# A change to a kernel

A Trainium2 kernel in Tile. Each change is traced through the code before it is run; then its result is given, and at the end why.

## The inputs

From the reference program:

~~~python
kernel_name = 'mk_gnn_preln_d4_gnn_r8_f90d67'
~~~

The reference program's inputs, by name, type and shape:

~~~text
x: float32 [6250, 128]
src: int32 [100000]
dst: int32 [100000]
edge_type_32: int32 [100000]
edge_weight1: float32 [100000, 1]
L0_gnn_W_fuse: float32 [128, 256]
L0_gnn_b_fuse: float32 [128]
L0_gnn_W_in: float32 [128, 128]
L0_gnn_b_in: float32 [128]
L0_gnn_complex_weight: float32 [65, 2]
L0_gnn_alpha: float32 []
L0_gnn_gamma: float32 [128]
L0_gnn_beta: float32 [128]
L1_gnn_weight: float32 [8, 128, 128]
L1_gnn_w_comp: float32 [32, 8]
L1_gnn_bias_param: float32 [128]
L2_gnn_W_gat: float32 [128, 128]
L2_gnn_att_src: float32 [8, 16]
L2_gnn_att_dst: float32 [8, 16]
L2_gnn_b_gat: float32 [128]
L2_gnn_W1: float32 [128, 512]
L2_gnn_b1: float32 [512]
L2_gnn_W2: float32 [512, 128]
L2_gnn_b2: float32 [128]
L2_gnn_ln1_g: float32 [128]
L2_gnn_ln1_b: float32 [128]
L2_gnn_ln2_g: float32 [128]
L2_gnn_ln2_b: float32 [128]
~~~

## The kernel

This version passes the check below. Parts that the changes do not touch are left out, as marked.

~~~python
from contextlib import ExitStack
import numpy as np
import concourse.bass as bass
import concourse.tile as tile
from concourse import mybir
from concourse._compat import with_exitstack
from concourse.masks import make_identity
F32 = mybir.dt.float32
I32 = mybir.dt.int32
BF16 = mybir.dt.bfloat16
F16 = mybir.dt.float16
AF = mybir.ActivationFunctionType
OP = mybir.AluOpType
# ... lines 14 to 16 left out
N = 6250
D = 128
E = 100000
P = 125
W = N // P
EC = E // P
CH = 128
# ... lines 24 to 29 left out
H = 8
# ... lines 31 to 33 left out
NF = D // 2 + 1
D0 = D + 8
SW = D + H
K_STEPS = 10
# ... lines 38 to 42 left out
FW = 49
FN = FP * FW
GN = 4
GW = FP // GN
NG = FW * GW
GB = (NG + 127) // 128
# ... lines 49 to 53 left out
HB = 8
EP = 125
LL = 782
LP = 128
HALO = 40
LK = LL + HALO
LT = 16
RW = D + 2 * H
# ... lines 62 to 68 left out
GD = 4
GS = 7
GL = 14
DW = 40
TW = FW - DW
LE = 145
E0 = E - LP * LE
LC = 5
# ... lines 77 to 79 left out
def general(ctx: ExitStack, tc: tile.TileContext, a: dict, out: bass.AP, ident):
    nc = tc.nc
    TT, TS, STT = nc.vector.tensor_tensor, nc.vector.tensor_scalar, nc.vector.scalar_tensor_tensor
    const = ctx.enter_context(tc.tile_pool(name="gconst", bufs=1))
    dram = ctx.enter_context(tc.tile_pool(name="gdram", bufs=1, space=bass.MemoryType.DRAM))
    def row_bcast(src, n, parts=P):
# ... lines 86 to 92 left out
    def nodes(table):
        return table.rearrange("(w p) d -> p w d", p=P)
# ... lines 95 to 112 left out
        STT(dst, z, NEG_SLOPE, z, op0=OP.mult, op1=OP.max)
# ... lines 114 to 120 left out
    def gather(tile_, table, idx, k):
        nc.gpsimd.indirect_dma_start(
            out=tile_, out_offset=None, in_=table,
            in_offset=bass.IndirectOffsetOnAxis(ap=idx[:, k:k + 1], axis=0))
# ... lines 125 to 131 left out
    def put_at(acc, win, part, op=OP.add):
        at = acc[:, bass.ds(win, 1), :].rearrange("p o d -> p (o d)")
        TT(at, at, part, op)
    def aggregate(acc, table, idx, width, weight=None, tag=""):
        wins = Windows()
        with tc.tile_pool(name=f"rows{tag}", bufs=12) as rp, tc.tile_pool(name=f"hot{tag}", bufs=6) as hp, \
# ... lines 138 to 140 left out
                rows = rp.tile([CH, width], F32, name="rows")
                gather(rows, table, idx, k)
                ps = ap.tile([P, width], F32, name="part")
# ... lines 144 to 146 left out
        ps = pp.tile([D, n, P], F32, name=f"{name}_ps")
# ... lines 148 to 177 left out
    lp = early.enter_context(tc.tile_pool(name="l0", bufs=1))
# ... lines 179 to 182 left out
    with tc.tile_pool(name="sort", bufs=1) as sp, tc.tile_pool(name="sort2", bufs=2) as sp2, \
# ... lines 184 to 187 left out
        for key in ("dst", "src", "edge_type_32"):
# ... lines 189 to 208 left out
        TS(win, dst_f, float(P), None, op0=OP.is_ge)
# ... lines 210 to 224 left out
        before = sp.tile([P, P], F32, name="before")
        nc.gpsimd.memset(before, 1.0)
        nc.gpsimd.affine_select(before, before, pattern=[[1, P]], compare_op=OP.is_gt, fill=0.0,
                                base=0, channel_multiplier=-1)
        row_base = pp.tile([P, W], F32, name="row_base")
        nc.tensor.matmul(row_base, before, total, start=True, stop=True)
# ... lines 231 to 254 left out
        STT(row_i, lane, float(NK), pos_i, op0=OP.mult, op1=OP.add)
# ... lines 256 to 325 left out
    with tc.tile_pool(name="l0b", bufs=1) as bp, tc.tile_pool(name="l0w", bufs=2) as wp:
# ... lines 327 to 338 left out
        with tc.tile_pool(name="l0ps", bufs=2, space=PSUM) as pp:
# ... lines 340 to 361 left out
            for w0, n in blocks:
                cols = slice(w0 * P, (w0 + n) * P)
                nc.scalar.activation(ot[:, cols], ot[:, cols], AF.Gelu, bias=sh, scale=sc)
                ps = pp.tile([P, n, D], F32, name="back")
                for i in range(n):
                    nc.tensor.transpose(ps[:, i, :], ot[:, (w0 + i) * P:(w0 + i + 1) * P], ident)
                TT(x[:, w0:w0 + n, :], x[:, w0:w0 + n, :], ps, OP.add)
    with tc.tile_pool(name="l1", bufs=1) as bp:
        acc = bp.tile([P, W, D], F32, name="acc1")
        with tc.tile_pool(name="l1h", bufs=1) as l1h, tc.tile_pool(name="l1w", bufs=2) as wp, \
# ... lines 372 to 376 left out
            for w0, n in blocks:
                ht = transpose_windows(pp, wp, h1, w0, n, "ht1")
                for i in range(n):
                    hr = wp.tile([P, R, D], F32, name="hr")
                    for q in range(R // 4):
# ... lines 382 to 386 left out
                        else:
                            nc.scalar.copy(hr[:, 4 * q:4 * q + 4, :], ps)
# ... lines 389 to 391 left out
        aggregate(acc, table1, rel_idx, D, weight=norm, tag="1")
        TT(acc, acc, bc_row(bias1), OP.add)
        STT(x.rearrange("p w d -> p (w d)"), acc.rearrange("p w d -> p (w d)"), 0.0,
            x.rearrange("p w d -> p (w d)"), op0=OP.max, op1=OP.add)
    early.close()
    with tc.tile_pool(name="l2", bufs=1) as lp:
# ... lines 398 to 404 left out
        rows2 = {key: row_bcast(a[f"L2_gnn_{key}"], D)
                 for key in ("att_src", "att_dst", "b_gat", "b2", "ln1_g", "ln1_b", "ln2_g", "ln2_b")}
        with tc.tile_pool(name="l2a", bufs=1) as l2a:
# ... lines 408 to 413 left out
            with tc.tile_pool(name="l2h", bufs=1) as l2h, tc.tile_pool(name="l2w", bufs=2) as wp, \
# ... lines 415 to 418 left out
                for w0, n in blocks:
# ... lines 420 to 423 left out
                    nc.scalar.copy(hw[:, w0:w0 + n, :D], ps)
# ... lines 425 to 428 left out
                nc.sync.dma_start(nodes(table2), hw)
# ... lines 430 to 432 left out
                nc.tensor.transpose(low_t, low, ident[:P, :P])
# ... lines 434 to 441 left out
                nc.sync.dma_start(nodes(table2s), mx)
            wins = Windows()
            with tc.tile_pool(name="mrows", bufs=12) as rp, tc.tile_pool(name="mhot", bufs=6) as hp, \
                    tc.tile_pool(name="mdiag", bufs=3) as dp, tc.tile_pool(name="mps", bufs=3, space=PSUM) as ap:
                for k in range(NK):
                    win = wins[k]
                    rows = rp.tile([CH, H], F32, name="mrow")
                    gather(rows, table2s, src_idx, k)
                    diag = dp.tile([CH, H, CH], F32, name="diag")
                    TT(diag, ident[:, None, :].to_broadcast([CH, H, CH]),
# ... lines 452 to 464 left out
            nc.sync.dma_start(nodes(table2d), dm)
# ... lines 466 to 473 left out
        with tc.tile_pool(name="grows", bufs=12) as rp, tc.tile_pool(name="ghot", bufs=6) as hp, \
                tc.tile_pool(name="gsm", bufs=6) as sp, tc.tile_pool(name="gps", bufs=6, space=PSUM) as ap:
            for k in range(NK):
                win = wins[k]
                rows = rp.tile([CH, SW], F32, name="grow")
                ends = rp.tile([CH, 2 * H], F32, name="gend")
                gather(ends, table2d, dst_idx, k)
                gather(rows, table2, src_idx, k)
# ... lines 482 to 486 left out
                msg = rp.tile([CH, SW], F32, name="gmsg")
# ... lines 488 to 494 left out
        with tc.tile_pool(name="l2f", bufs=1) as fp, tc.tile_pool(name="l2fw", bufs=2) as wp, \
# ... lines 496 to 506 left out
            for w0, n in blocks:
                ht = transpose_windows(pp, wp, h, w0, n, "ht3")
                ff = wp.tile([D, FB, n * P], F32, name="ff")
                for f in range(FB):
                    ps = pp.tile([D, n * P], F32, name="ff_ps")
                    nc.tensor.matmul(ps, w1[:, f * D:(f + 1) * D], ht, start=True, stop=True)
                    nc.scalar.activation(ff[:, f, :], ps, AF.Relu, bias=b1[:, f:f + 1])
# ... lines 514 to 524 left out
    with tc.tile_pool(name="l3", bufs=1) as lp:
# ... lines 526 to 528 left out
        d9 = lp.tile([P, W], F32, name="d9")
        with tc.tile_pool(name="ln3", bufs=1) as lnp:
            ln_relu(lnp, h, x)
        TS(d9, dinv, 1.0 - ALPHA, None, op0=OP.mult)
        TT(acc, h, dinv[:, :, None].to_broadcast([P, W, D]), OP.mult)
        nc.sync.dma_start(nodes(table3), acc)
        TS(h, h, ALPHA, None, op0=OP.mult)
        with tc.For_i(0, K_STEPS, 1):
            aggregate(acc, table3, src_idx, D, tag="3")
            for w0 in range(0, W, 10):
                ws = slice(w0, w0 + 10)
                TT(xk[:, ws], acc[:, ws], d9[:, ws, None].to_broadcast([P, 10, D]), OP.mult)
                TT(xk[:, ws], xk[:, ws], h[:, ws], OP.add)
                TT(acc[:, ws], xk[:, ws], dinv[:, ws, None].to_broadcast([P, 10, D]), OP.mult)
                nc.sync.dma_start(nodes(table3)[:, ws], acc[:, ws])
        STT(x.rearrange("p w d -> p (w d)"), xk.rearrange("p w d -> p (w d)"), 0.0,
            x.rearrange("p w d -> p (w d)"), op0=OP.max, op1=OP.add)
        nc.sync.dma_start(nodes(out), x)
# ... lines 547 to 549 left out
def in_turn(n, *stages):
    for turn in range(n + len(stages) - 1):
        for at, stage in reversed(list(enumerate(stages))):
            if 0 <= turn - at < n:
                stage(turn - at)
def _fast(ctx, tc, a, out, pre):
    nc = tc.nc
    TT, TS, STT = nc.vector.tensor_tensor, nc.vector.tensor_scalar, nc.vector.scalar_tensor_tensor
    ident, eps, deg = pre["ident"], pre["eps"], pre["deg"]
    P, W = FP, FW
    const = ctx.enter_context(tc.tile_pool(name="fconst", bufs=1))
    dram = ctx.enter_context(tc.tile_pool(name="fdram", bufs=1, space=bass.MemoryType.DRAM))
    right = ExitStack()
    base = right.enter_context(tc.tile_pool(name="fbase", bufs=1, side="right"))
    def row_bcast(src, n, parts=P, pool=None):
        t = (pool or const).tile([parts, n], F32, name=f"row_{src.tensor.name}")
        nc.scalar.dma_start(t, bass.AP(tensor=src.tensor, offset=src.offset, ap=[[0, parts], [1, n]]))
# ... lines 567 to 571 left out
    def nodes(table):
        return table.rearrange("(w p) d -> p w d", p=P)
    full = N // P
    tail = N - full * P
    blocks = [(w, min(4, W - w)) for w in range(0, W, 4)]
    NB = len(blocks)
    def layer_norm(pool, dst, src, n, relu=False, scale=None):
# ... lines 579 to 588 left out
        if scale is not None:
            TT(v, v, scale, OP.mult)
        STT(m, mv[:, :n, 0], -1.0, v, op0=OP.mult, op1=OP.mult)
        for i in range(n):
            nc.scalar.activation(dst[:, i, :], src[:, i, :], AF.Relu if relu else AF.Identity,
                                 bias=m[:, i:i + 1], scale=v[:, i:i + 1])
    def bc_row(row, n):
        return row[:, None, :].to_broadcast([P, n, row.shape[-1]])
    def leaky(dst, z):
        STT(dst, z, NEG_SLOPE, z, op0=OP.mult, op1=OP.max)
    def gather(tile_, table, idx, k):
        nc.gpsimd.indirect_dma_start(
            out=tile_, out_offset=None, in_=table,
            in_offset=bass.IndirectOffsetOnAxis(ap=idx[:, k:k + 1], axis=0))
    def transposed(pp, sp, src, n, name):
        ps = pp.tile([D, 4, P], F32, name=f"{name}_ps")
        for i in range(n):
            nc.tensor.transpose(ps[:, i, :], src[:, i, :], ident)
        t = sp.tile([D, 4 * P], F32, name=name)
        nc.scalar.copy(t[:, :n * P], ps[:, :n, :].rearrange("d n p -> d (n p)"))
# ... lines 609 to 615 left out
    src_e = const.tile([LP, LE], I32, name="src_e")
    same_e = const.tile([LP, LE], F32, name="same_e")
    end_e = const.tile([P, TW], I32, name="end_e")
    carry_e = const.tile([P, TW], I32, name="carry_e")
# ... lines 620 to 624 left out
    x_kept = dram.tile([FN, D], F32, name="x_kept")
    z_at = [dram.tile([FN, D], F32, name=f"z_at{i}") for i in range(2)]
    z_first = dram.tile([FN, D], F32, name="z_first")
    scan3 = dram.tile([LP * LE + 1, D], F32, name="scan3")
    carry3 = dram.tile([LP + 1, D], F32, name="carry3")
    adj = dram.tile([DW, P, W * P], F8, name="adj")
# ... lines 631 to 649 left out
    reach = {step: late.tile([LP, LK], F32, name=f"reach{step}") for step in (1, 2, 4, 8)}
# ... lines 651 to 662 left out
    stats = keyp.tile([D, N // 250, 6], F32, name="stats")
# ... lines 664 to 669 left out
    nc.gpsimd.memset(x[:, full, :], 0.0)
    nc.sync.dma_start(x[:, :full, :], nodes(a["x"][0:full * P, :]))
    nc.sync.dma_start(x[:tail, full, :], a["x"][full * P:N, :])
    with tc.tile_pool(name="csr_k", bufs=1) as sp, tc.tile_pool(name="csr_kps", bufs=2, space=PSUM) as pp2:
# ... lines 674 to 681 left out
        got = sp.tile([128, GB, CH], I32, name="p_got")
        for b in range(GB):
            nc.gpsimd.indirect_dma_start(
                out=got[:, b, :], out_offset=None, in_=overlap,
                in_offset=bass.IndirectOffsetOnAxis(ap=row_i[:, b:b + 1], axis=0))
        first = sp.tile([128, GB], F32, name="p_first")
        nc.gpsimd.iota(first, pattern=[[128 * GN, GB]], base=0, channel_multiplier=GN,
                       allow_small_or_imprecise_dtypes=True)
        flat = got.rearrange("p b c -> p (b c)")
# ... lines 691 to 694 left out
        key = sp.tile(cols, F32, name="p_key")
        fl = lambda t: t.rearrange("p b c -> p (b c)")
        TS(fl(t_i), flat, 13, None, op0=OP.arith_shift_right)
        TT(loc, t_i, first[:, :, None].to_broadcast(cols), OP.subtract)
        TS(fl(ok), fl(loc), 0.0, None, op0=OP.is_ge)
        STT(fl(ok), fl(loc), float(GN), fl(ok), op0=OP.is_lt, op1=OP.mult)
        TS(fl(t_i), flat, 8191, None, op0=OP.bitwise_and)
        TS(fl(t_i), fl(t_i), 7, None, op0=OP.arith_shift_right)
        STT(fl(key), fl(t_i), float(GN), fl(loc), op0=OP.mult, op1=OP.add)
        STT(fl(key), fl(key), 1.0, fl(ok), op0=OP.add, op1=OP.mult)
        TS(fl(key), fl(key), -1.0, None, op0=OP.add)
        TS(fl(t_i), flat, FP - 1, None, op0=OP.bitwise_and)
        nc.vector.tensor_copy(fl(loc), fl(t_i))
        for b0 in range(0, GB, 4):
            n = min(4, GB - b0)
            for t, to in ((key, key_v), (loc, key_s)):
                ps = pp2.tile([CH, 4, 128], F32, name="p_ps")
                for i in range(n):
                    nc.tensor.transpose(ps[:, i, :], t[:, b0 + i, :], ident)
                nc.scalar.copy(to[:, b0 * 128:(b0 + n) * 128], ps[:, :n, :].rearrange("p b c -> p (b c)"))
    with tc.tile_pool(name="fprep", bufs=1) as qp, tc.tile_pool(name="fprep_ps", bufs=1, space=PSUM) as pq:
# ... lines 716 to 728 left out
        for half, wt in ((0, w1t), (1, w2t)):
            ps = pq.tile([D, D], F32, name="sq_ps", bufs=2)
            nc.tensor.transpose(ps, wf[:, half * D:(half + 1) * D], ident)
# ... lines 732 to 736 left out
        STT(fa, dft[:, 0, :], cw[:, 0:1], fa, op0=OP.mult, op1=OP.add)
        TS(fb, dft[:, 1, :], cw[:, 0:1], None, op0=OP.mult)
        STT(fb, dft[:, 0, :], cw[:, 1:2], fb, op0=OP.mult, op1=OP.add)
# ... lines 740 to 746 left out
        STT(w1t, ws_ps, alpha, w1t, op0=OP.mult, op1=OP.add)
        bs_ps = pq.tile([D, 1], F32, name="bs_ps")
        nc.tensor.matmul(bs_ps, filt, b_in, start=True, stop=True)
        STT(bias0, bs_ps, alpha, b_fuse, op0=OP.mult, op1=OP.add)
# ... lines 751 to 757 left out
    def chores(sp):
# ... lines 759 to 769 left out
        nc.scalar.dma_start(scan3[LP * LE:, :], zero[0:1, :D])
        nc.scalar.dma_start(carry3[0:1, :], zero[0:1, :D])
        dst_e = sp.tile([LP, LE], I32, name="dst_e")
        nc.sync.dma_start(dst_e, a["dst"][E0:].rearrange("(p k) -> p k", k=LE))
        nc.sync.dma_start(src_e, a["src"][E0:].rearrange("(p k) -> p k", k=LE))
# ... lines 775 to 778 left out
        yield
        STT(rel_l, src_l, float(R), typ_l, op0=OP.mult, op1=OP.add)
        nc.vector.memset(same[:, 0:1], 0.0)
        yield
        TT(same[:, 1:], dst_l[:, 1:], dst_l[:, :LK - 1], OP.is_equal)
        yield
# ... lines 785 to 789 left out
        for step, t in reach.items():
            TT(t[:, :LK - step], dst_l[:, step:], dst_l[:, :LK - step], OP.is_equal)
            yield
            TS(t[:, :LK - step], t[:, :LK - step], BIG, -BIG, op0=OP.mult, op1=OP.add)
        has = sp.tile([P, W], F32, name="has")
        TS(has, deg, 0.5, None, op0=OP.is_gt)
# ... lines 796 to 800 left out
        yield
# ... lines 802 to 807 left out
        for w0 in range(0, W, 7):
# ... lines 809 to 812 left out
            yield
        STT(row, row, float(HALO), last, op0=OP.mult, op1=OP.add)
# ... lines 815 to 817 left out
        yield
        nc.vector.memset(same_e[:, 0:1], 0.0)
        TT(same_e[:, 1:], dst_e[:, 1:], dst_e[:, :LE - 1], OP.is_equal)
        edge = sp.tile([P, LP - 1], F32, name="edge")
        nc.gpsimd.iota(edge, pattern=[[LE, LP - 1]], base=LE, channel_multiplier=0,
                       allow_small_or_imprecise_dtypes=True)
        at = {}
        for key in ("last", "first"):
            t = sp.tile([P, TW], F32, name=f"{key}_e")
            if key == "last":
                TS(t, pre["ends"][:, DW:], -1.0 - E0, None, op0=OP.add)
            else:
                TT(t, pre["ends"][:, DW:], deg[:, DW:], OP.subtract)
                TS(t, t, -float(E0), None, op0=OP.add)
            lane = sp.tile([P, TW], F32, name=f"lane_{key}")
            for w0 in range(0, TW, 5):
                n = min(5, TW - w0)
# ... lines 835 to 838 left out
            at[key] = t, lane
            yield
        t = at["last"][0]
        TS(t, t, -float(LP * LE), None, op0=OP.add)
        TT(t, t, has[:, DW:], OP.mult)
        TS(end_e, t, float(LP * LE), None, op0=OP.add)
        t = at["first"][1]
        TT(t, at["last"][1], t, OP.is_gt)
        TT(carry_e, t, at["last"][1], OP.mult)
        yield
        for r in range(R):
            TS(wr[:, r, :], basis[:, 0, :], comp[:, r * B:r * B + 1], None, op0=OP.mult)
            for b in range(1, B):
                STT(wr[:, r, :], basis[:, b, :], comp[:, r * B + b:r * B + b + 1], wr[:, r, :],
                    op0=OP.mult, op1=OP.add)
            yield
    with tc.tile_pool(name="bxs", bufs=1) as bx, tc.tile_pool(name="bps", bufs=2, space=PSUM) as bps, \
            tc.tile_pool(name="dps", bufs=2, space=PSUM) as dps, \
            tc.tile_pool(name="ops", bufs=1, space=PSUM) as ops, ExitStack() as building:
        xs = bx.tile([P, W, 3, D], BF16, name="xs0")
        eye = bx.tile([P, P], BF16, name="eye")
        nc.vector.tensor_copy(eye, ident)
# ... lines 861 to 865 left out
        def parted(b):
# ... lines 867 to 869 left out
            to = xs[:, w0:w0 + n]
            nc.scalar.copy(to[:, :, 0, :], h)
            TT(r1, h, to[:, :, 0, :], OP.subtract)
            nc.scalar.copy(to[:, :, 1, :], r1)
# ... lines 874 to 882 left out
        def dense(ps, stag, wins):
            for s in wins:
                nc.tensor.matmul(ps, stag[:, s, :], xs[:, s].rearrange("p t d -> p (t d)"),
                                 start=(s == 0), stop=(s == W - 1))
        agg = {}
        def finish(w, ps):
# ... lines 889 to 892 left out
            STT(t, ps[:, D:2 * D], rc[:, w:w + 1], t, op0=OP.mult, op1=OP.add)
            STT(t, ps[:, 2 * D:3 * D], rc[:, w:w + 1], t, op0=OP.mult, op1=OP.add)
            if w % 4 == 3 or w == W - 1:
# ... lines 896 to 901 left out
                for i in range(N // 250):
# ... lines 903 to 909 left out
        behind = None
        for w in range(W + 1):
            if w < W:
                stag = bst.tile([P, W, P], F8, name="stag")
            if behind is not None:
                ps_d = dps.tile([P, 3 * D], F32, name="dense0")
            for q in range(GW // 4):
                if w < W:
# ... lines 918 to 924 left out
                    for i in range(4):
                        at = (4 * q + i) % HB
                        nc.tensor.matmul(ps[:, i // 2, (i % 2) * HG:(i % 2 + 1) * HG], s[:, at // 2, :, at % 2],
                                         v[:, at // 2, :, at % 2], start=True, stop=True)
                    for i in range(2):
                        at = (4 * q + 2 * i) * GN
                        nc.scalar.activation(stag[:, :, at:at + 2 * GN].rearrange("p s (g d) -> p g s d", g=2),
                                             ps[:, i, :2 * HG].rearrange("p (g s d) -> p g s d", g=2, d=GN), AF.Copy,
                                             accum_out=lane_sum[:, g // 2 + i:g // 2 + i + 1], saturate=False)
                if behind is not None:
                    per = (W + GW // 4 - 1) // (GW // 4)
                    dense(ps_d, behind, range(q * per, min(W, (q + 1) * per)))
                if q % 4 == 3:
                    next(between, None)
            if behind is not None:
                finish(w - 1, ps_d)
            if w < W:
                if w < DW:
# ... lines 943 to 946 left out
                behind = stag
        for _ in between:
# ... lines 949 to 952 left out
        nc.tensor.transpose(most_t, most, ident)
# ... lines 954 to 966 left out
    with tc.tile_pool(name="fl1w", bufs=2) as wp, tc.tile_pool(name="fl1hr", bufs=3) as hp, \
# ... lines 968 to 970 left out
        def gelu_back(b):
            w0, n = blocks[b]
            cols = slice(w0 * P, (w0 + n) * P)
            nc.scalar.activation(long[:, cols], long[:, cols], AF.Gelu, bias=sh, scale=sc)
            ps = pp.tile([P, 4, D], F32, name="back", bufs=2)
            for i in range(n):
                nc.tensor.transpose(ps[:, i, :], long[:, (w0 + i) * P:(w0 + i + 1) * P], ident)
# ... lines 978 to 984 left out
        def relations(b):
            w0, n = blocks[b]
            for i in range(n):
                hr = hp.tile([P, R, D], F32, name="hr")
                for q in range(R // 4):
# ... lines 990 to 994 left out
                    else:
                        nc.scalar.copy(hr[:, 4 * q:4 * q + 4, :], ps)
# ... lines 997 to 999 left out
    with tc.tile_pool(name="fl1r", bufs=4) as rp:
        before = None
        for k0 in range(0, LK, LT):
            n = min(LT, LK - k0)
            rows = rp.tile([LP, LT, D], F32, name="rows1")
            for t in range(n):
                k = k0 + t
                gather(rows[:, t, :], table1, rel_l, k)
                nc.scalar.activation(rows[:, t, :], rows[:, t, :], AF.Copy, scale=norm_l[:, k:k + 1])
                if k:
                    prev = rows[:, t - 1, :] if t else before[:, LT - 1, :]
                    STT(rows[:, t, :], prev, same[:, k:k + 1], rows[:, t, :], op0=OP.mult, op1=OP.add)
            before = rows
            nc.sync.dma_start(lanes(scan1)[:, k0:k0 + n, :], rows[:, :n, :])
    l2 = ExitStack()
    l2p = l2.enter_context(tc.tile_pool(name="fl2", bufs=1, side="right"))
    hw = l2p.tile([P, W, SW], F32, name="hw")
    a_d = l2p.tile([P, W, H], F32, name="a_d")
    own = l2p.tile([P, W, H], F32, name="own")
# ... lines 1019 to 1025 left out
    for i, key in enumerate(("ln1_g", "ln1_b")):
        nc.scalar.dma_start(ln1[:, i:i + 1], a[f"L2_gnn_{key}"].rearrange("(p o) -> p o", o=1))
    rows2 = {key: row_bcast(a[f"L2_gnn_{key}"], D, pool=l2p)
             for key in ("att_src", "att_dst", "b_gat", "ln2_g", "ln2_b")}
    wg = l2p.tile([D, SW + H], F32, name="wg")
    nc.sync.dma_start(wg[:, :D], a["L2_gnn_W_gat"])
    with tc.tile_pool(name="fl2w", bufs=2) as wp, tc.tile_pool(name="fl2ps", bufs=2, space=PSUM) as pp:
        for i, att in enumerate(("att_src", "att_dst")):
# ... lines 1034 to 1037 left out
        got, ht2 = {}, {}
        def take1(b):
            w0, n = blocks[b]
            got[b] = wp.tile([P, 4, D], F32, name="got1", bufs=4)
            for i in range(n):
                gather(got[b][:, i, :], scan1, end_row, w0 + i)
        def end1(b):
            w0, n = blocks[b]
            g = got[b][:, :n, :]
            TT(g, g, bc_row(bias1, n), OP.add)
            xb = x[:, w0:w0 + n, :].rearrange("p w d -> p (w d)")
            STT(xb, g.rearrange("p w d -> p (w d)"), 0.0, xb, op0=OP.max, op1=OP.add)
# ... lines 1050 to 1055 left out
        def rows_2(b):
# ... lines 1057 to 1060 left out
            nc.scalar.copy(hw[:, w0:w0 + n, :], ps[:, :n, :SW])
            nc.vector.tensor_copy(a_d[:, w0:w0 + n, :], ps[:, :n, SW:SW + H])
            nc.sync.dma_start(nodes(table2)[:, w0:w0 + n, :], hw[:, w0:w0 + n, :])
        def scatter_2(b):
            w0, n = blocks[b]
            for w in range(w0, w0 + n):
# ... lines 1067 to 1069 left out
                tc.declare_no_dep(st.ins, group="begin", reason="rows differ")
                tc.add_to_no_dep_group("begin", st.ins)
        in_turn(NB, take1, end1, norm2, turn2, rows_2, scatter_2)
    with tc.tile_pool(name="fl2d", bufs=1) as l2d, tc.tile_pool(name="fl2r", bufs=4) as rp, \
# ... lines 1074 to 1079 left out
        before = up = None
        for k0 in range(0, LK, LT):
            n = min(LT, LK - k0)
            ks = slice(k0, k0 + n)
            rows = rp.tile([LP, LT, RW], F32, name="rows2")
            for t in range(n):
                gather(rows[:, t, :SW], table2, src_l, k0 + t)
            by_head = lambda t: t[:, :H * (n + 1)].rearrange("p (h t) -> p h t", h=H)
            cut_h = sp.tile([LP, H * (LT + 1)], F32, name="cut2")
            nc.scalar.copy(by_head(cut_h), cut[:, k0 // LT, None, :n + 1].to_broadcast([LP, H, n + 1]))
            zt_flat = sp.tile([LP, H * (LT + 1)], F32, name="zt2")
            zt = by_head(zt_flat)
            if k0:
# ... lines 1093 to 1105 left out
            step = 1
            while step < n:
                far = sp.tile([LP, LT, H], F32, name="far2")
                TT(far[:, :n - step], top[:, step:], reach[step][:, k0:k0 + n - step, None].to_broadcast(
                    [LP, n - step, H]), OP.add)
                TT(top[:, :n - step], top[:, :n - step], far[:, :n - step], OP.max)
                step *= 2
# ... lines 1113 to 1119 left out
            if k0:
                less = sp.tile([LP, H], F32, name="less2")
                TS(less, top_before[:, :, LT], cut[:, k0 // LT, 1:2], None, op0=OP.add)
# ... lines 1123 to 1125 left out
                TT(carry[:, :D].rearrange("p (h c) -> p h c", h=H),
                   before[:, LT - 1, :D].rearrange("p (h c) -> p h c", h=H),
                   less[:, :, None].to_broadcast([LP, H, C]), OP.mult)
                TT(carry[:, D:], before[:, LT - 1, D:SW], less, OP.mult)
                TT(rows[:, 0, :SW], rows[:, 0, :SW], carry, OP.add)
            for t in range(1, n):
                STT(rows[:, t, :SW], rows[:, t - 1, :SW], same[:, k0 + t:k0 + t + 1], rows[:, t, :SW],
                    op0=OP.mult, op1=OP.add)
            before = rows
            nc.sync.dma_start(lanes(scan2)[:, ks, :], rows[:, :n, :])
        TT(own, hw[:, :, D:], a_d, OP.add)
        leaky(own, own)
# ... lines 1138 to 1141 left out
    parts = [last.enter_context(tc.tile_pool(name="fl3x0", bufs=1)).tile([P, W, 2, D], F32R, name="xr0")]
    with tc.tile_pool(name="fl2f", bufs=2) as fp, tc.tile_pool(name="fl2fps", bufs=1, space=PSUM) as pp, \
            tc.tile_pool(name="fl2fps2", bufs=2, space=PSUM) as pp2:
        got, fac, h1, ht3, ffs, us, z0 = ({} for _ in range(7))
        shape4 = lambda n: [P, n, H, C]
        def take2(b):
            w0, n = blocks[b]
            got[b] = fp.tile([P, 4, RW], F32, name="got2", bufs=3)
            for i in range(n):
                gather(got[b][:, i, :], scan2, end_row, w0 + i)
        def weigh(b):
            w0, n = blocks[b]
            g, o = got[b][:, :n, :], own[:, w0:w0 + n, :]
# ... lines 1155 to 1164 left out
        def attend(b):
# ... lines 1166 to 1169 left out
            for dst, src, i in ((u, got[b][:, :n, :D], 0), (v, hw[:, w0:w0 + n, :D], 1)):
# ... lines 1171 to 1178 left out
        def inner(b):
            n = blocks[b][1]
            ps = pp.tile([D, 4, P], F32, name="ht3_ps")
            for i in range(n):
                nc.tensor.transpose(ps[:, i, :], h1[b][:, i, :], ident)
            ht = ht3[b] = fp.tile([D, 4 * P], F32, name="ht3")
            nc.scalar.activation(ht[:, :n * P], ps[:, :n, :].rearrange("d n p -> d (n p)"), AF.Identity,
                                 bias=ln1[:, 1:2], scale=ln1[:, 0:1])
            ff = ffs[b] = fp.tile([D, FB, 4 * P], F32, name="ff")
            for f in range(FB):
                ps = pp2.tile([D, 4 * P], F32, name="ff_ps")
                nc.tensor.matmul(ps[:, :n * P], w1[:, f * D:(f + 1) * D], ht[:, :n * P], start=True, stop=True)
                nc.scalar.activation(ff[:, f, :n * P], ps[:, :n * P], AF.Relu, bias=b1[:, f:f + 1])
        def outer(b):
            n = blocks[b][1]
            po = pp2.tile([D, 4 * P], F32, name="fo_ps")
            for f in range(FB):
                nc.tensor.matmul(po[:, :n * P], w2[:, f, :], ffs[b][:, f, :n * P], start=(f == 0), stop=(f == FB - 1))
            ut = fp.tile([D, 4 * P], F32, name="u2t")
            STT(ut[:, :n * P], po[:, :n * P], b2, ht3[b][:, :n * P], op0=OP.add, op1=OP.add)
            us[b] = pp2.tile([P, 4, D], F32, name="u2_ps")[:, :n, :]
            for i in range(n):
                nc.tensor.transpose(us[b][:, i, :], ut[:, i * P:(i + 1) * P], ident)
        def norm4(b):
            w0, n = blocks[b]
            t = fp.tile([P, 4, D], F32, name="n4")[:, :n, :]
            layer_norm(fp, t, us[b], n)
            TT(t, t, bc_row(rows2["ln2_g"], n), OP.mult)
            xb = x[:, w0:w0 + n, :]
            TT(xb, xb, t, OP.add)
            nc.sync.dma_start(nodes(x_kept)[:, w0:w0 + n, :], xb)
        def norm5(b):
            w0, n = blocks[b]
            z0[b] = fp.tile([P, 4, D], F32, name="z0")[:, :n, :]
            layer_norm(fp, z0[b], x[:, w0:w0 + n, :], n, relu=True, scale=dinv[:, w0:w0 + n])
        def part5(b):
            w0, n = blocks[b]
            t = fp.tile([P, 4, D], F32, name="z_hi")[:, :n, :]
            TS(t.bitcast(I32), z0[b].bitcast(I32), -4096, None, op0=OP.bitwise_and)
            nc.scalar.copy(parts[0][:, w0:w0 + n, 0, :], t)
            TT(parts[0][:, w0:w0 + n, 1, :], z0[b], t, OP.subtract)
            nc.sync.dma_start(nodes(z_at[0])[:, w0:w0 + n, :], z0[b])
            t = fp.tile([P, 4, D], F32, name="z_al")[:, :n, :]
            TS(t, z0[b], ALPHA, None, op0=OP.mult)
            nc.sync.dma_start(nodes(z_first)[:, w0:w0 + n, :], t)
        in_turn(NB, take2, weigh, attend, norm3, inner, outer, norm4, norm5, part5)
    l2.close()
    mid.close()
    right.close()
    d9 = const.tile([P, W], F32, name="d9")
    back = const.tile([P, W], F32, name="back3")
    TT(d9, dinv, dinv, OP.mult)
    TS(d9, d9, 1.0 - ALPHA, None, op0=OP.mult)
# ... lines 1232 to 1297 stand in the diff
        nc.sync.dma_start(am[:, :, :wide * P],
# ... lines 1299 to 1364 stand in the diff
    nc = tc.nc
    TT, TS, STT = nc.vector.tensor_tensor, nc.vector.tensor_scalar, nc.vector.scalar_tensor_tensor
    const = ctx.enter_context(tc.tile_pool(name="pre", bufs=1))
    dram = ctx.enter_context(tc.tile_pool(name="pre_dram", bufs=1, space=bass.MemoryType.DRAM))
    ident = const.tile([128, 128], F32, name="ident_p")
    make_identity(nc, ident)
    eps = const.tile([128, 1], F32, name="eps_p")
    nc.vector.memset(eps, EPS)
    deg = const.tile([FP, FW], F32, name="deg")
    ends = const.tile([FP, FW], F32, name="ends")
    iota_s = const.tile([CH, FP, 2], BF16, name="iota_s")
    nc.gpsimd.iota(iota_s, pattern=[[1, FP], [0, 2]], base=0, channel_multiplier=0,
                   allow_small_or_imprecise_dtypes=True)
    flag = const.tile([1, 1], I32, name="flag")
    redo = const.tile([1, 1], I32, name="redo")
    packed = dram.tile([E + EPAD], I32, name="packed")
    overlap = dram.tile([OVR, CH], I32, name="overlap")
    starts = dram.tile([NG], F32, name="starts")
    with tc.tile_pool(name="csr", bufs=1) as sp, tc.tile_pool(name="csr2", bufs=4) as sp2, \
            tc.tile_pool(name="csr_ps", bufs=1, space=PSUM) as pp, \
            tc.tile_pool(name="csr_ps2", bufs=2, space=PSUM) as pp2:
        dst_i = sp.tile([EP, EC], I32, name="p_dst")
        src_i = sp.tile([EP, EC], I32, name="p_src")
        next_i = sp.tile([EP, EC], I32, name="p_next")
        line = a["dst"]
        nc.sync.dma_start(dst_i, line.rearrange("(p c) -> p c", c=EC))
        nc.scalar.dma_start(src_i, a["src"].rearrange("(p c) -> p c", c=EC))
        nc.vector.memset(next_i, N)
        nc.sync.dma_start(next_i[:EP - 1], line[1:1 + (EP - 1) * EC].rearrange("(p c) -> p c", c=EC))
        nc.sync.dma_start(next_i[EP - 1:EP, :EC - 1], line[1 + (EP - 1) * EC:E].rearrange("(o c) -> o c", o=1))
        pk = sp.tile([EP, EC], I32, name="p_pk")
        TS(pk, dst_i, 13, None, op0=OP.logical_shift_left)
        TT(pk, pk, src_i, OP.bitwise_or)
        nc.sync.dma_start(packed[0:E].rearrange("(p c) -> p c", c=EC), pk)
        rest = sp.tile([16, EPAD // 16], I32, name="p_rest")
        nc.vector.memset(rest, 8191 << 13)
        nc.scalar.dma_start(packed[E:E + EPAD].rearrange("(p c) -> p c", p=16), rest)
# ... lines 1402 to 1428 left out
        nc.tensor.transpose(deg_ps, cnt, ident[:FW, :FW])
# ... lines 1430 to 1434 left out
        before = sp.tile([FW, FW], F32, name="p_before")
        nc.gpsimd.memset(before, 1.0)
        nc.gpsimd.affine_select(before, before, pattern=[[1, FW]], compare_op=OP.is_gt, fill=0.0,
                                base=0, channel_multiplier=-1)
        base_ps = pp2.tile([FW, 1], F32, name="p_ps")
        nc.tensor.matmul(base_ps, before, run[:, FP - 1:FP], start=True, stop=True)
# ... lines 1441 to 1445 left out
        nc.tensor.transpose(end_ps, end, ident[:FW, :FW])
# ... lines 1447 to 1459 left out
        STT(over, most, float(HALO) + 0.5, over, op0=OP.is_gt, op1=OP.max)
        least = sp.tile([FW, 1], F32, name="p_least")
        nc.gpsimd.memset(least, float(E0) - 0.5)
        nc.gpsimd.affine_select(least, least, pattern=[[0, 1]], compare_op=OP.is_ge, fill=-1.0,
                                base=-DW, channel_multiplier=1)
# ... lines 1465 to 1467 left out
        nc.tensor.transpose(bad_t, bad, ident[:EP, :EP])
        sums = sp.tile([1, 2], F32, name="p_sums")
        nc.vector.tensor_reduce(sums[:, 0:1], bad_t, AX.X, OP.max)
        over_t = pp2.tile([1, FW], F32, name="p_ps")
        nc.tensor.transpose(over_t, over, ident[:FW, :FW])
        nc.vector.tensor_reduce(sums[:, 1:2], over_t, AX.X, OP.max)
        worst = sp.tile([1, 1], F32, name="p_worst")
        nc.vector.tensor_reduce(worst, sums, AX.X, OP.max)
        TS(flag, worst, 0.5, None, op0=OP.is_lt)
        TS(redo, worst, 0.5, None, op0=OP.is_ge)
    _, (go,) = nc.values_load_multi_w_load_instructions(
        flag[0:1, 0:1], engines=list(ENGINES), min_val=0, max_val=1,
        skip_runtime_bounds_check_because="it is a comparison's result")
    pre = dict(ident=ident, eps=eps, deg=deg, ends=ends, iota_s=iota_s, overlap=overlap, starts=starts, redo=redo)
    with tc.If(go):
        fast(tc, a, out, pre)
    _, (again,) = nc.values_load_multi_w_load_instructions(
        redo[0:1, 0:1], engines=list(ENGINES), min_val=0, max_val=1,
        skip_runtime_bounds_check_because="it is a comparison's result")
    with tc.If(again):
        general(tc, a, out, ident)
# ... lines 1489 to 1493 left out
_OUTS = [((N, D), 'float32')]
def _dft_constants():
# ... lines 1496 to 1499 left out
    scale = np.full((NF, 1), 2.0 / D)
    scale[[0, NF - 1]] = 1.0 / D
    return np.stack([np.cos(angle), s], axis=1).astype(np.float32), scale.astype(np.float32)
def build(arrays_in):
    import concourse.bacc as _bacc
    nc = _bacc.Bacc("TRN2", target_bir_lowering=False, num_devices=1)
    arrays, args = {}, {}
    dft, scale = _dft_constants()
    for name, v in [*((n, arrays_in[n]) for n in _INS), ("dft", dft), ("dft_scale", scale)]:
        v = np.ascontiguousarray(v)
        arrays[f"in_{name}_dram"] = v
        args[name] = nc.dram_tensor(f"in_{name}_dram", v.shape, mybir.dt.from_np(v.dtype), kind="ExternalInput").ap()
    (shape, dtype), = _OUTS
    out = nc.dram_tensor("out_0_dram", shape, mybir.dt.from_np(np.dtype(dtype)), kind="ExternalOutput").ap()
    with tile.TileContext(nc) as tc:
        gnn4_kernel(tc, args, out)
# ... lines 1516 to 1521 left out
~~~

## The check

Each version is built for the chip and then run in the instruction-level simulator with its race detector on. The run must end, and the outputs must be finite and agree with the reference within bounds. A version can fail by a data race, a semaphore race, a deadlock, NaN or inf, wrong values, a read of memory that it has not written, or a refusal by the build. The simulator fills memory that was never written with NaN and refuses most reads of bytes that still belong to an earlier tile. Tile gives a tile its slot at its first write; tiles of one tag take their slots in the order in which the code first writes them, while other ready work may be reordered; a deadlock over slots is found when the kernel is built.

## Change 1, to the kernel above

~~~diff
--- before.py
+++ after.py
@@ -1232,66 +1232,57 @@
     nc.vector.reciprocal(back, dinv)
     parts.append(last.enter_context(tc.tile_pool(name="fl3x1", bufs=1)).tile([P, W, 2, D], F32R, name="xr1"))
     ap, cp, yp, sp, rp, ep = (last.enter_context(tc.tile_pool(name=f"fl3{k}", bufs=n))
-                              for k, n in (("a", 3), ("c", 3), ("y", 2), ("s", 2), ("r", 6), ("e", 2)))
+                              for k, n in (("a", 3), ("c", 3), ("y", 2), ("s", 2), ("r", 5), ("e", 2)))
     pp = last.enter_context(tc.tile_pool(name="fl3ps", bufs=3, space=PSUM))
     pt = last.enter_context(tc.tile_pool(name="fl3pt", bufs=2, space=PSUM))
-    def next_rows(step, w0, n, sums):
-        first = sp.tile([P, GD, D], F32, name="first3")[:, :n, :]
-        nc.sync.dma_start(first, nodes(z_first)[:, w0:w0 + n, :])
-        z = sp.tile([P, GD, D], F32, name="z3")[:, :n, :]
-        for i in range(n):
-            STT(z[:, i, :], sums[:, i, :], d9[:, w0 + i:w0 + i + 1], first[:, i, :], op0=OP.mult, op1=OP.add)
-        if step < K_STEPS - 1:
-            nc.sync.dma_start(nodes(z_at[(step + 1) % 2])[:, w0:w0 + n, :], z)
-            new = parts[(step + 1) % 2][:, w0:w0 + n]
-            t = sp.tile([P, GD, D], F32, name="split_t")[:, :n, :]
+    plan = []
+    def then(time, do, *args):
+        plan.append((time, len(plan), do, args))
+    def rows_behind(time, step, w0, n, at):
+        out_at, kind = step == K_STEPS - 1, "t" if n == 3 else ""
+        pool, wide = (ep, 3) if n == 3 else (sp, GD)
+        z_to, new = z_at[(step + 1) % 2], parts[(step + 1) % 2][:, w0:w0 + n]
+        def fetch():
+            at["first"] = pool.tile([P, wide, D], F32, name=f"first3{kind}")
+            nc.sync.dma_start(at["first"], nodes(z_first)[:, w0:w0 + n, :])
+        def scale():
+            z = at["z"] = at["more"] if kind else pool.tile([P, wide, D], F32, name="z3")
+            for i in range(n):
+                STT(z[:, i, :], at["sums"][:, i, :], d9[:, w0 + i:w0 + i + 1], at["first"][:, i, :],
+                    op0=OP.mult, op1=OP.add)
+            t = at["t"] = at["own"] if kind else pool.tile([P, wide, D], F32, name="split_t")
+            if out_at:
+                nc.sync.dma_start(t, nodes(x_kept)[:, w0:w0 + n, :])
+                return
             TS(t.bitcast(I32), z.bitcast(I32), -4096, None, op0=OP.bitwise_and)
-            nc.scalar.copy(new[:, :, 0, :], t)
             TT(new[:, :, 1, :], z, t, OP.subtract)
-            return
-        xb = sp.tile([P, GD, D], F32, name="split_t")[:, :n, :]
-        nc.sync.dma_start(xb, nodes(x_kept)[:, w0:w0 + n, :])
-        for i in range(n):
-            nc.scalar.activation(z[:, i, :], z[:, i, :], AF.Relu, scale=back[:, w0 + i:w0 + i + 1])
-        TT(xb, xb, z, OP.add)
-        m = min(n, full - w0)
-        nc.sync.dma_start(nodes(out[0:full * P, :])[:, w0:w0 + m, :], xb[:, :m, :])
-        if m < n:
-            nc.sync.dma_start(out[full * P:N, :], xb[:tail, m, :])
-    def gathers(step):
-        for k0 in range(0, LE, LC):
-            rows = rp.tile([LP, LC, D], F32, name="rows3")
-            for t in range(LC):
-                gather(rows[:, t, :], z_at[step % 2], src_e, k0 + t)
-            yield rows
-    def running(k0, rows, before):
-        for t in range(LC):
-            if k0 + t:
-                prev = rows[:, t - 1, :] if t else before[:, LC - 1, :]
-                STT(rows[:, t, :], prev, same_e[:, k0 + t:k0 + t + 1], rows[:, t, :], op0=OP.mult, op1=OP.add)
-        nc.sync.dma_start(scan3[0:LP * LE].rearrange("(p k) d -> p k d", k=LE)[:, k0:k0 + LC, :], rows)
-        if k0 + LC == LE:
-            nc.sync.dma_start(carry3[1:LP + 1, :], rows[:, LC - 1, :])
-    def fetched(step, w0):
-        own, got, more = (ep.tile([P, 3, D], F32, name=f"{k}3") for k in ("own", "got", "more"))
-        nc.sync.dma_start(own, nodes(z_at[step % 2])[:, w0:w0 + 3, :])
-        for i in range(3):
-            gather(got[:, i, :], scan3, end_e, w0 - DW + i)
-            gather(more[:, i, :], carry3, carry_e, w0 - DW + i)
-        return own, got, more
-    def gathered_rows(step, w0, own, got, more):
-        TT(got, got, more, OP.add)
-        TT(got, got, own, OP.add)
-        next_rows(step, w0, 3, got)
+        def keep():
+            if out_at:
+                for i in range(n):
+                    nc.scalar.activation(at["z"][:, i, :], at["z"][:, i, :], AF.Relu,
+                                         scale=back[:, w0 + i:w0 + i + 1])
+            else:
+                nc.scalar.copy(new[:, :, 0, :], at["t"])
+        def store():
+            if not out_at:
+                nc.sync.dma_start(nodes(z_to)[:, w0:w0 + n, :], at["z"])
+                return
+            xb = at["t"]
+            TT(xb, xb, at["z"], OP.add)
+            m = min(n, full - w0)
+            nc.sync.dma_start(nodes(out[0:full * P, :])[:, w0:w0 + m, :], xb[:, :m, :])
+            if m < n:
+                nc.sync.dma_start(out[full * P:N, :], xb[:tail, m, :])
+        then(time - 3, fetch)
+        then(time, scale)
+        then(time + 0.6, keep)
+        then(time + (1.2 if out_at else 0.5), store)
     order = [(g, c) for c0, c1 in ((0, 5), (5, 7)) for g in (0, 1) for c in range(c0, c1)]
     order += [(g, c) for g in range(2, DW // GD) for c in range(7)]
     NP = len(order)
-    pieces = [(step, g, c) for step in range(K_STEPS) for g, c in order]
     loads, casts, sums = {}, {}, {}
-    def load(n):
-        step, g, c = pieces[n]
-        if c not in (0, 2, 4, 5):
-            return
+    def load(key):
+        step, g, c = key
         s0 = c * GS
         wide = GS if c == 4 else 2 * GS
         am = ap.tile([P, GD, 2 * GS * P], F8, name="am")
@@ -1299,66 +1290,83 @@
                           adj[g * GD:(g + 1) * GD, :, s0 * P:(s0 + wide) * P].rearrange("w p c -> p w c"))
         for i in range(wide // GS):
             loads[step, g, c + i] = am[:, :, i * GS * P:(i + 1) * GS * P]
-    def cast(n):
-        ar = cp.tile([P, GS, GD, P], F32R, name="ar")
-        frm = loads.pop(pieces[n]).rearrange("p w (s c) -> p s w c", c=P)
+    def cast(key, n):
+        ar = casts[key] = cp.tile([P, GS, GD, P], F32R, name="ar")
+        frm = loads.pop(key).rearrange("p w (s c) -> p s w c", c=P)
         if n % 3 == 2:
             nc.vector.tensor_copy(ar, frm)
         else:
             nc.scalar.copy(ar, frm)
-        casts[n] = ar
-    def product(n):
-        step, g, c = pieces[n]
-        if c == 0:
+    def product(key, i0, i1):
+        step, g, c = key
+        if c == 0 and i0 == 0:
             sums[g] = pp.tile([D, GD * P], F32, name="dense3")
-        ps, ar, xs = sums[g], casts.pop(n), parts[step % 2]
-        for i in range(GS):
+        for i in range(i0, i1):
             s = c * GS + i
             for part in range(2):
-                nc.tensor.matmul(ps, xs[:, s, part, :], ar[:, i].rearrange("p w c -> p (w c)"),
+                nc.tensor.matmul(sums[g], parts[step % 2][:, s, part, :], casts[key][:, i].rearrange("p w c -> p (w c)"),
                                  start=(s == 0 and part == 0), stop=(s == W - 1 and part == 1))
-        if c == 6:
-            y = yp.tile([D, GD * P], F32, name="y3")
-            nc.scalar.copy(y, ps)
-            return step, g, y
-    def turned(step, g, y):
-        yt = pt.tile([P, GD, D], F32, name="yt3")
+    def evict(g, at):
+        at["y"] = yp.tile([D, GD * P], F32, name="y3")
+        nc.scalar.copy(at["y"], sums[g])
+    def turn_back(at):
+        at["sums"] = pt.tile([P, GD, D], F32, name="yt3")
         for i in range(GD):
-            nc.tensor.transpose(yt[:, i, :], y[:, i * P:(i + 1) * P], ident)
-        next_rows(step, g * GD, GD, yt)
+            nc.tensor.transpose(at["sums"][:, i, :], at["y"][:, i * P:(i + 1) * P], ident)
+    def collect(step, k, tiles):
+        tiles[k] = rp.tile([LP, LC, D], F32, name="rows3")
+        for t in range(LC):
+            gather(tiles[k][:, t, :], z_at[step % 2], src_e, k * LC + t)
+    def run_on(k, tiles):
+        for t in range(LC):
+            col = k * LC + t
+            if col:
+                prev = tiles[k][:, t - 1, :] if t else tiles[k - 1][:, LC - 1, :]
+                STT(tiles[k][:, t, :], prev, same_e[:, col:col + 1], tiles[k][:, t, :], op0=OP.mult, op1=OP.add)
+    def put_down(k, tiles):
+        nc.sync.dma_start(scan3[0:LP * LE].rearrange("(p k) d -> p k d", k=LE)[:, k * LC:(k + 1) * LC, :], tiles[k])
+        if (k + 1) * LC == LE:
+            nc.sync.dma_start(carry3[1:LP + 1, :], tiles[k][:, LC - 1, :])
+    def fetch_ends(w0, at):
+        at["got"], at["more"] = (ep.tile([P, 3, D], F32, name=f"{k}3") for k in ("got", "more"))
+        for i in range(3):
+            gather(at["got"][:, i, :], scan3, end_e, w0 - DW + i)
+            gather(at["more"][:, i, :], carry3, carry_e, w0 - DW + i)
+    def fetch_own(step, w0, at):
+        at["own"] = ep.tile([P, 3, D], F32, name="own3")
+        nc.sync.dma_start(at["own"], nodes(z_at[step % 2])[:, w0:w0 + 3, :])
+    def add_up(at):
+        TT(at["got"], at["got"], at["more"], OP.add)
+        TT(at["got"], at["got"], at["own"], OP.add)
+        at["sums"] = at["got"]
+    for step in range(K_STEPS):
+        for at, (g, c) in enumerate(order):
+            n, key = step * NP + at, (step, g, c)
+            if c in (0, 2, 4, 5):
+                then(n - 4.8, load, key)
+            then(n - 2, cast, key, n)
+            then(n, product, key, 0, 3)
+            then(n + 0.45, product, key, 3, GS)
+            if c == 6:
+                state = {}
+                then(n + 1, evict, g, state)
+                then(n + 1.4, turn_back, state)
+                rows_behind(n + 1.75, step, g * GD, GD, state)
+        tiles, n = {}, step * NP
+        for k in range(LE // LC):
+            there = n + 1.91 * k + 6.5
+            then(max(there - 8, n + 1.3), collect, step, k, tiles)
+            then(there, run_on, k, tiles)
+            then(there + 0.8, put_down, k, tiles)
+        for j in range(TW // 3):
+            state, w0, there = {}, DW + 3 * j, n + 65.2 + 2.3 * j
+            then(there - 3.2, fetch_ends, w0, state)
+            then(there - 2.5, fetch_own, step, w0, state)
+            then(there, add_up, state)
+            rows_behind(there + 0.05, step, w0, 3, state)
     with tc.manual_schedule():
-        AHEAD, LOAD_AHEAD = 2, 5
-        for n in range(LOAD_AHEAD):
-            load(n)
-        for n in range(AHEAD):
-            cast(n)
-        group, before, incoming, come, fetching = None, None, None, [], []
-        for n, (step, g, c) in enumerate(pieces):
-            at = n % NP
-            if n + LOAD_AHEAD < len(pieces):
-                load(n + LOAD_AHEAD)
-            if n + AHEAD < len(pieces):
-                cast(n + AHEAD)
-            behind = group
-            group = product(n)
-            if behind is not None:
-                turned(*behind)
-            if fetching and at in (66, 68, 0):
-                gathered_rows(*fetching.pop(0))
-            if at == 0:
-                incoming, come, tiles = gathers(step), [], 0
-            if come and 1.95 * (come[0][0] // LC) + 5.5 <= at:
-                k0, rows = come.pop(0)
-                running(k0, rows, before)
-                before = rows
-            while tiles < LE // LC and 1.95 * tiles <= at + 5:
-                come.append((tiles * LC, next(incoming)))
-                tiles += 1
-            if at in (62, 64, 66):
-                w0 = DW + 3 * (at - 62) // 2
-                fetching.append((step, w0) + fetched(step, w0))
-        turned(*group)
-        gathered_rows(*fetching.pop(0))
+        for _, _, do, args in sorted(plan, key=lambda p: p[:2]):
+            do(*args)
     last.close()
 @with_exitstack
 def gnn4_kernel(ctx: ExitStack, tc: tile.TileContext, a: dict, out: bass.AP):
~~~

### Trace

1. The diff, in order:
 - Pool `r` (tag `rows3`) drops from 6 to 5 buffers.
 - `next_rows` becomes `rows_behind`, split into `fetch`, `scale`, `keep` and `store`. Three-window blocks use pool `ep` (new tag `first3t`) and reuse the `more3` and `own3` tiles. Four-window blocks keep `first3`, `z3` and `split_t` in `sp`.
 - `gathers`/`running`/`fetched`/`gathered_rows` become `collect`, `run_on`, `put_down`, `fetch_ends`, `fetch_own` and `add_up`. They touch `scan3`, `carry3` and `z_at`.
 - `load` and `cast` are keyed by (step, g, c), and `product` is cut at window 3 of 7.
 - The end of `product` and `turned` become `evict` and `turn_back` (`y3`, PSUM `dense3` and `yt3`).
 - The loop under `manual_schedule` becomes a plan sorted by time.

2. Constants. `order` has 10 + 4 + 8*7 = 70 entries, so NP = 70. Column c == 6 stands at 11, 13, 20, 27, ..., 69. LE // LC = 29 tiles and TW // 3 = 3 tail blocks. Dependencies follow code order, so the sorted order must place every write before its reads.

3. Does `collect` read `z_at[step % 2]` after all its rows are stored? Group 9 has base time 69 + 1.75 = 70.75, and its `store` is at +0.5, which is 1.25 in the next step. The last tail block has `there` = 65.2 + 4.6 = 69.8, and its store is at 70.35, or 0.35 in the next step. The first `collect` is at `max(there - 8, n + 1.3)` = 1.3. The margin of 0.05 is thin but the order holds, and Tile tracks the DRAM tile.
 In the other direction, a step's first store into `z_at[(step+1)%2]` is at 13.25. The previous step's last reader is `fetch_own` at -2.7.

4. Are both halves of `parts` ready for `product`? `scale` writes half 1 and `keep` writes half 0. Group 9 (windows 36..39) is kept at 1.35 of the next step, and the tail at 0.45. Windows 35..41 are first read by c = 5 at index 10. Column 4 (windows 28..34) is read at index 4; group 8 ends at index 62 and is kept at 62 + 1.75 + 0.6 = 64.35 of the step before. Overwriting starts at 12.75, after the last read of the old contents at -0.55. No stale half is read.

5. `rows3` with 5 slots. Tile k is gathered at 1.91k - 1.5 (tiles 0 and 1 at 1.3), run at 1.91k + 6.5 and put down at +0.8. `run_on(k+1)` also reads `tiles[k]`, at 1.91k + 8.41. `collect(k+5)` comes at 1.91k + 8.05, which is 0.36 before that last reader. With k = 0, tile 5 is gathered at 8.05 while `run_on(1)` is at 8.41. Does this deadlock?
 The GpSimd gather waits for a later Vector instruction. `run_on(1)` needs tile 1, gathered at 1.3, and tile 0. Vector work before 8.41 is casts, `scale`, the previous step's `add_up` and earlier `run_on`, which need loads, matmuls and gathers all placed earlier. None needs a GpSimd instruction at or after 8.05, so the engine queues form no cycle.
 Does the manual order admit such a forward wait at all? The old loop with 6 slots creates tile 6 at `at` = 7 (11.7 <= 12), while tile 0 is last read by `running` of tile 1 at `at` = 8 (7.45 <= 8). The same forward wait therefore already builds; only its length differs. Middle trip k = 14: 34.79 against 35.15, same shape. Last: tile 28 is collected at 51.98 and `run_on(24)` is at 52.34. The next step's tiles start at 71.3, after 60.78.

6. `scan3` and `carry3`. The last `put_down` is at 59.98 + 0.8 = 60.78. `fetch_ends` runs at 62.0, 64.3 and 66.6. The next step's first `put_down` is at 77.3. The rows at `scan3[LP*LE:]` and `carry3[0:1]` remain those written in `chores`.

7. `ep` slots, two per tag, blocks 2.3 apart. Block j+2 takes `got3`/`more3` at `there_j` + 1.4. The last use of `more` as `z` is `store` at +1.25 in the last step. `own3` is retaken at +2.1 and `first3t` at +1.65, while their last uses are at +1.25 and +0.05. Only three blocks exist per step, so the third is the tight one, and it fits.
 Is aliasing harmful? `add_up` reads `more` and `own` first; `scale` then overwrites `more` from `got` and `first`, then `own` by `TS` or by the `x_kept` load. All contents are consumed before they are replaced, and same-tile hazards are tracked.

8. `sp` slots. Groups 0 and 1 are scaled at 12.75 and 14.75, group 2 at 21.75. `first3` for group 2 is fetched at 18.75, after group 0's scale. `z3` and `split_t` end at +1.2, before the third allocation.

9. `am` (3 slots): the load for index 9 is at 4.2 and needs the third-earlier load (index 4), cast at 2. The load for 25 at 20.2 needs index 19's pair, cast by 18. `ar` (3 slots): cast n+3 at n+1 follows the second half of product n at n + 0.45. Column keys 3, 1 and 6 are supplied by wide loads; 4 is single. `dense3`: groups 0, 1, 2 open at 0, 5, 14 in separate banks; group 3 opens at 21, after `evict` of group 0 at 12. `evict` at n+1 follows the stop matmul. The start flag still occurs once, at s = 0, part 0. The Trainium skill's PSUM page lets one group accumulate over many matmuls once the first has cleared its bank, so the split changes nothing.

10. Final rows. In the last step `keep` (Relu) is at +0.6 and `store` at +1.2, so the add sees the activated `z`. With w0 = 46, m = 2 and row 2 goes to `out[6144:6250]` with 106 partitions. Each `first` tile is exactly as wide as its block.

11. Space in bytes per partition: `parts` 100352, `am` 21504, `ar` 43008, `y3` 4096, `sp` 12288, `rows3` 12800, `ep` 12288: 206336. Printed small constants add about 3.6 KB, giving about 209920 against the roughly 212992 that the Trainium skill's SBUF page gives as usable. Growth over the old version is 3072 - 2560 = 512. Unprinted constants prevent an exact total; printed lines show no overflow.

12. Operands: `STT` with one PSUM input on Vector, copies to F32R and DMA between SBUF and DRAM keep their old kinds; GpSimd touches no PSUM. The closures take their own `at`, and each block has its own `state`.

13. Weighing: the riskiest access is `collect(k+5)` reusing tile k's slot before `run_on(k+1)`. It closes because `run_on(k+1)` depends only on gathers already ahead in the GpSimd queue. The 0.05 margin of `store` before `collect` also holds. The remaining doubt is the space total. The forecast is that the check is passed.

Verdict before the run: it passes the check (chance of passing: 86 in 100).

### Result

The version passed the check. It also gave the right result on a Trainium2 chip.

## Why change 1 passed

A near version produced NaN or inf:

~~~text
NonfiniteError: z_at1_1203 has 1920 nan elements, 11.71875% of the runs that the gather moves
~~~

From that version to this one:

~~~diff
--- before.py
+++ after.py
@@ -1356,5 +1356,5 @@
         for k in range(LE // LC):
             there = n + 1.91 * k + 6.5
-            then(there - 8, collect, step, k, tiles)
+            then(max(there - 8, n + 1.3), collect, step, k, tiles)
             then(there, run_on, k, tiles)
             then(there + 0.8, put_down, k, tiles)
~~~

The easiest place to break is the first gather of a step. `collect` reads `z_at[step % 2]`, which the previous step's `store` closures fill. The plan is executed in sorted time order, and Tile derives dependencies from the order in which accesses are written. A gather placed before a store therefore gets no wait on it.

Relative to the new step, the late stores are tail block 2 (windows 46 to 48) at 0.35 and group 9 (windows 36 to 39) at 69 + 1.75 + 0.5 - 70 = 1.25. `max(there - 8, n + 1.3)` moves tiles 0 and 1 from -1.5 and 0.41 to 1.3, behind both stores. Tile 2, at 2.32, never needed the bound.

The near version lacks it. Tile 0 then precedes both stores, and tile 1 precedes group 9's. For step 1 those rows of `z_at[1]` have never been written, so they hold the simulator's NaN. The message's 1920 elements are 15 rows of 128, and 11.71875% is 15 of the 128 rows that one gather moves. That is likely a gather of step 1's tile 0 or 1; the message does not name the instruction. In later steps the buffer would hold values from two steps earlier (not run separately). The deciding rule comes from the code, and the message confirms it.

The trace in hindsight. Step 3 decided it: it placed the last store at 1.25 and the first `collect` at 1.3, which is the margin the near version loses. Step 13 ranked the `rows3` slot reuse above that margin, though the near version's run shows the `store` before `collect` order to be the one that breaks.

One figure in step 11 is false: "Printed small constants add about 3.6 KB". The printed tiles of `fconst` and `pre` come to 1624 + 1428 = 3052 bytes, or 3360 when each is padded to 32 bytes.

The space total rested on left-out constants, and step 5's forward wait rested on what the builder admits. The pass settles both: the build found room and no deadlock.

To carry over. When a loop is turned into a time-sorted plan, compare the earliest read of each double-buffered DRAM table in one step with the latest store to it from the step before, including the stores that spill past the step's end. A read sorted ahead of its store gets no wait on it.
